# A change to a kernel

A Trainium2 kernel in raw Bass. Each change is traced through the code before it is run; then its result is given, and at the end why.

## The inputs

From the reference program:

~~~python
kernel_name = 'mk_flamingo_gated_d1_seqx_r4_173a1c'
~~~

The reference program's inputs, by name, type and shape:

~~~text
x: float32 [2, 1024, 256]
ctx_1024: float32 [2, 154, 256]
mask_BxS2_bf1: bool [2, 154]
g_xattn: float32 [1]
g_ffn: float32 [1]
L0_xattn_Wq: float32 [256, 256]
L0_xattn_bq: float32 [256]
L0_xattn_Wk: float32 [256, 256]
L0_xattn_bk: float32 [256]
L0_xattn_Wv: float32 [256, 256]
L0_xattn_bv: float32 [256]
L0_xattn_Wo: float32 [256, 256]
L0_xattn_bo: float32 [256]
L0_ffn_Wg: float32 [256, 8]
L0_ffn_W1: float32 [8, 256, 1024]
L0_ffn_b1: float32 [8, 1024]
L0_ffn_W2: float32 [8, 1024, 256]
L0_ffn_b2: float32 [8, 256]
~~~

## The kernel

This version passes the check below. Parts that the changes do not touch are left out, as marked.

~~~python
from contextlib import ExitStack
import concourse.bass as bass
import numpy as np
from concourse import mybir
P = 128
F32, F16, I32, U8 = mybir.dt.float32, mybir.dt.float16, mybir.dt.int32, mybir.dt.uint8
ALU = mybir.AluOpType
ACT = mybir.ActivationFunctionType
AX_X = mybir.AxisListType.X
N_HEADS = 16
TOP_K = 2
EPS = 1e-5
RSQRT_MAGIC = 0x5F3759DF
MASKED = -10000.0
TILES_PER_UNIT = 2
def build(nc, x, ctx, mask, g_xattn, g_ffn, wq, bq, wk, bk, wv, bv, wo, bo, wg, w1, b1, w2, b2, out):
    B, L, D = x.shape
    S = ctx.shape[1]
    E = wg.shape[1]
    F = w1.shape[2]
    N = B * L
    T = N // P
    HD = D // N_HEADS
    VC = 32
    B2_ROWS = 33
    KC = D // P
    NPAIR = N_HEADS // 2
    UT = TILES_PER_UNIT * P
    U = N // UT
    UNITS_PER_BATCH = L // UT
    S2 = S - P
    SP = P + 32
    FC = F // P
    NT = (N * TOP_K + E * (P - 1)) // P
    TAB = (NT + 7) // 8 * 8
    W_CHUNK = 1024
    W_SCALE = 64.0
    PLACES = 8
    LEAD = 3
    EXPERTS_PER_LOAD = 8
    assert D == 256 and HD == 16 and 0 < S2 <= 32 and E == 8
    ROW_ONE = 96
    ROW_MAX = 97
    ROWS = ROW_MAX + N_HEADS
    SCORE_SCALE = 1.0 / float(np.sqrt(HD))
    MASK_ADDEND = MASKED / SCORE_SCALE
    x_t = x.rearrange("b l d -> (b l) d").rearrange("(t p) d -> p t d", p=P)
    out_t = out[0:N, :].rearrange("(t p) d -> p t d", p=P)
    xn2_dram = nc.dram_tensor("xn2_scratch", [N, D], F32).ap()
    xn2_t = xn2_dram.rearrange("(t p) d -> p t d", p=P)
    es = ExitStack()
    with es:
        def sb(name, shape, dt=F32):
            return es.enter_context(nc.sbuf_tensor(name, shape, dt))
        def sem(name):
            return es.enter_context(nc.semaphore(name))
# ... lines 57 to 63 left out
        ident, pad_mask = sb("ident", [P, P]), sb("pad_mask", [P, 1])
        Z = sb("Z", [P, T, E])
# ... lines 66 to 72 left out
            b2_stage = sb("b2_stage", [B2_ROWS, E * D])
# ... lines 74 to 118 left out
            before = sb("before", [P, P], F16)
# ... lines 120 to 146 left out
        bank = [es.enter_context(nc.psum_tensor(f"bank{i}", [P, 512], F32)) for i in range(8)]
        XT_BANKS, Y_BANKS, H_BANKS = bank[4:6], bank[6:8], bank[0:4]
        K_BANKS, V_BANKS = bank[6:8], (bank[3], bank[2])
# ... lines 150 to 153 left out
        kst_zeroed, ident_zeroed, consts_made, select_made = sem("kst_zeroed"), sem("ident_zeroed"), sem("consts_made"), sem("select_made")
# ... lines 155 to 173 left out
        w_high, w_setup_ready = sem("w_high"), sem("w_setup_ready")
        exp_z_made, chosen_made, ranked = sem("exp_z_made"), sem("chosen_made"), sem("ranked")
        at_place_made, tab_filled, tables_made = sem("at_place_made"), sem("tab_filled"), sem("tables_made")
        b2_zeroed, b2_loaded, b2_high, b2_made, x2_stored = sem("b2_zeroed"), sem("b2_loaded"), sem("b2_high"), sem("b2_made"), sem("x2_stored")
        gathered = [sem(f"gathered{i}") for i in range(3)]
        xt_filled, xh_made, xl_made = sem("xt_filled"), sem("xh_made"), sem("xl_made")
        h_filled, gelu_done, hh_made, hl_made = sem("h_filled"), sem("gelu_done"), sem("hh_made"), sem("hl_made")
        h_used, y_made, scattered = sem("h_used"), sem("y_made"), sem("scattered")
        def x_unit(u):
            return X_early[:, 2 * u:2 * u + 2, :] if u < 2 else X_late[:, 2 * u - 4:2 * u - 2, :]
        ITEMS = NPAIR + 2
        FRAMES = range(U + 2)
        def live(u):
            return 0 <= u < U
        A_USES = [("xT", 0), ("xT", 1), ("maxT", 0), ("xT", 2)]
        A_USES += [(k, u + d) for u in FRAMES for k, d in (("xn2T", -2), ("outT", -1), ("attnT", -1), ("maxT", 1), ("xT", 3)) if live(u + d)]
        Q_USES = [("q", 0), ("q", 1), ("q", 2)]
        Q_USES += [(k, u + d) for u in FRAMES for k, d in (("logits", -2), ("outT", -1), ("wo", -1), ("q", 3)) if live(u + d)]
        a_nth = {use: n + 1 for n, use in enumerate(A_USES)}
        q_nth = {use: n + 1 for n, use in enumerate(Q_USES)}
        QST_PER_USE, MAX_PER_USE = 12 * 16, 2 * 16
        KST_SP, KST_POOL = 16 * 8, 16 * 16
        def item_heads(i):
            return ("pair", i - 1 - i // 5) if i % 5 else ("late", i // 5)
        chunks = [(w1[e, k * P:(k + 1) * P, :], *(W1[:, v, e, k * F * 2:(k + 1) * F * 2].bitcast(F16) for v in range(2)))
                  for e in range(E) for k in range(KC)]
        chunks += [(w2[e, k * P:(k + 4) * P, :].rearrange("(c p) d -> p c d", p=P),
                    *(W2[:, v, e, k * D * 2:(k + 4) * D * 2].bitcast(F16) for v in range(2)))
                   for e in range(E) for k in range(0, FC, 4)]
        SETUP_CHUNKS = 4
        W_SLOTS = {u: ((0, 3, 7), (0, 3, 6, 8))[u % 2] if u < U else () for u in FRAMES}
        w_steps = [(u, i) for u in FRAMES for i in W_SLOTS[u]]
        assert len(w_steps) == len(chunks) - SETUP_CHUNKS
        bias_at = {SETUP_CHUNKS - 1: 0, **{SETUP_CHUNKS + w_steps.index((u - 1, W_SLOTS[u - 1][0])): u for u in range(1, U)}}
        def max_items(u, i):
            return [(u + 1, NPAIR + 2 * i + k) for k in range(2)] if i < 4 else [(u + 2, 2 * (i - 6) + k) for k in range(2)] if i >= 6 else []
        def stack_keys(engine, grp, src, rs, landed):
            for r in rs:
                row = 32 * grp + 16 * (r % 2)
                engine.dma_start(kst[row:row + 16, :, r // 2:NPAIR:4, r % 2, 0:S],
                                 src[16 * r:16 * r + 16, :, :, :].rearrange("p b c s -> p (b c) s")).then_inc(landed, 16)
        def send_query_high(engine, v, groups=(0, 2)):
            for grp in groups:
                for r in range(4):
                    engine.dma_start(qst[v % 3][32 * grp:32 * grp + 32, r:NPAIR:4, :],
                                     qh[32 * r:32 * r + 32, :, :]).then_inc(qst_landed[v % 3], 16)
        def send_query_low(engine, v):
            for r in range(4):
                engine.dma_start(qst[v % 3][32:64, r:NPAIR:4, :],
                                 ql[32 * r:32 * r + 32, :, :]).then_inc(qst_landed[v % 3], 16)
        block = es.enter_context(nc.Block())
        @block.sync
        def _(sp):
# ... lines 227 to 235 left out
            stack_keys(sp, 0, kh, range(8), kst_sp_landed)
            sp.wait_ge(select_made, 2)
            sp.wait_ge(mask_row_made, 1)
            for b in range(B):
                sp.dma_start(kst[ROW_ONE:ROW_ONE + 1, b, :, :, 0:S].rearrange("p n a s -> p (n a) s"),
                             mask_h[ROW_ONE:ROW_ONE + 1, b * S:(b + 1) * S].unsqueeze(1).broadcast_to([1, N_HEADS, S])).then_inc(mask_row_landed, 16)
            sp.wait_ge(q_high, 1)
            send_query_high(sp, 0, (2,))
            for u in range(4, U):
                sp.dma_start(x_unit(u), x_t[:, 2 * u:2 * u + 2, :]).then_inc(x_loaded[u], 16)
            def send_maxima(v):
                sp.wait_ge(a_evac, a_nth["maxT", v])
                for j in range(2):
                    sp.dma_start(qst[v % 3][ROW_MAX:ROWS, :, j * P:(j + 1) * P],
                                 negmaxT[16 * j:16 * j + 16, :].unsqueeze(1).broadcast_to([16, NPAIR, P])
                                 ).then_inc(max_landed[v % 3], 16)
            def send_query(v):
                sp.wait_ge(q_high, v + 1)
                if v >= 3:
                    sp.wait_ge(s2_filled, ITEMS * (v - 2))
                send_query_high(sp, v)
                sp.wait_ge(q_free, q_nth["q", v])
                send_query_low(sp, v)
            send_query(1)
            send_maxima(0)
            send_query(2)
            for u in FRAMES:
                if live(u + 1):
                    send_maxima(u + 1)
                if live(u - 1):
                    v = u - 1
                    sp.wait_ge(ln2_done, v + 1)
                    sp.dma_start(xn2_t[:, 2 * v:2 * v + 2, :], xn2[:, :, :]).then_inc(xn2_stored, 16)
                    sp.dma_start(out_t[:, 2 * v:2 * v + 2, :], x_unit(v)).then_inc(x2_stored, 16)
                    if v == 0:
                        sp.dma_start(out[N:N + P, :], X_early[:, 0, :]).then_inc(x2_stored, 16)
                if live(u + 3):
                    send_query(u + 3)
            sp.wait_ge(x2_stored, 16 * (U + 1))
        @block.gpsimd
        def _(pool):
            nc.gpsimd.memset(ident[:, :], 0.0).then_inc(ident_zeroed, 1)
            nc.gpsimd.memset(pad_mask[:, :], 1.0).then_inc(ident_zeroed, 1)
            pool.wait_ge(ident_zeroed, 2)
            nc.gpsimd.affine_select(out=ident[:, :], in_=ident[:, :], compare_op=ALU.not_equal, fill=1.0, base=0,
                                    pattern=[[-1, P]], channel_multiplier=1).then_inc(consts_made, 1)
            for j in range(4):
                pool.wait_ge(consts_made, j + 1)
                part = pad_mask[32 * j:32 * j + 32, :]
                nc.gpsimd.affine_select(out=part, in_=part, compare_op=ALU.is_ge, fill=0.0, base=S2 - 1,
                                        pattern=[[0, 1]], channel_multiplier=-1).then_inc(consts_made, 1)
            pool.wait_ge(consts_made, 5)
            for b in range(B):
                nc.gpsimd.memset(kst[:, b, :, :, :], 0.0).then_inc(kst_zeroed, 1)
            pool.wait_ge(kst_zeroed, B)
            for b in range(B):
                sel = kst[ROW_ONE:ROW_ONE + 32, b, :, :, 0:S].rearrange("p n a s -> p (n a) s")
                nc.gpsimd.affine_select(out=sel, in_=sel, compare_op=ALU.not_equal, fill=1.0, base=-1,
                                        pattern=[[-1, N_HEADS], [0, S]], channel_multiplier=1).then_inc(select_made, 1)
            def load(n):
                src = chunks[n][0]
                dst = W_stage[n % 2][:, :]
                if len(src.shape) == 3:
                    dst = dst.rearrange("p (c d) -> p c d", c=4)
                pool.dma_start(dst, src).then_inc(w_staged[n % 2], 16)
            pool.wait_ge(x_loaded[0], 16)
            load(0)
            pool.wait_ge(kst_zeroed, 2)
            pool.wait_ge(kv_made, 2 * KC - 1)
            stack_keys(pool, 1, kh, range(8), kst_pool_landed)
            pool.wait_ge(kv_made, 2 * KC)
            stack_keys(pool, 2, kl, range(8), kst_pool_landed)
            load(1)
            pool.wait_ge(select_made, B)
            nc.gpsimd.memset(b2_stage[:, :], 0.0).then_inc(b2_zeroed, 1)
            pool.wait_ge(b2_zeroed, 1)
            for n, (_, high, low) in enumerate(chunks):
                if n in bias_at:
                    u = bias_at[n]
                    pool.wait_ge(bo_gated, 1)
                    pool.wait_ge(ln1_done, u + 1)
                    nc.gpsimd.tensor_tensor(x_unit(u), x_unit(u),
                                            bias_o[:, :].unsqueeze(1).broadcast_to([P, 2, D]), ALU.add).then_inc(x_biased, 1)
                if n < SETUP_CHUNKS:
                    pool.wait_ge(w_high, n + 1)
                    nc.gpsimd.tensor_tensor(low, W_stage[n % 2][:, :], high, ALU.subtract).then_inc(w_setup_ready, 1)
                if n + 2 < len(chunks):
                    if n < SETUP_CHUNKS:
                        pool.wait_ge(w_setup_ready, n + 1)
                    else:
                        pool.wait_ge(w_ready, n + 1 - SETUP_CHUNKS)
                    load(n + 2)
            pool.wait_ge(q_free, len(Q_USES))
            pool.wait_ge(xn2_stored, 16 * U)
            nc.gpsimd.memset(ones[:, :], 1.0).then_inc(consts2_made, 1)
            nc.gpsimd.memset(before[:, :], 1.0).then_inc(consts2_made, 1)
            nc.gpsimd.memset(lower[:, :, :], 1.0).then_inc(consts2_made, 1)
            pool.wait_ge(consts2_made, 3)
            nc.gpsimd.affine_select(out=before[:, :], in_=before[:, :], compare_op=ALU.is_gt, fill=0.0, base=0,
                                    pattern=[[1, P]], channel_multiplier=-1).then_inc(consts2_made, 1)
            nc.gpsimd.affine_select(out=lower[:, :, :], in_=lower[:, :, :], compare_op=ALU.is_gt, fill=0.0, base=0,
                                    pattern=[[1, E], [-1, E]], channel_multiplier=0).then_inc(consts2_made, 1)
            exact = dict(allow_small_or_imprecise_dtypes=True)
            nc.gpsimd.iota(iota_slot[:, :], pattern=[[1, P]], base=0, channel_multiplier=0, **exact).then_inc(consts2_made, 1)
            nc.gpsimd.iota(iota_tile[:, :], pattern=[[1, TAB]], base=0, channel_multiplier=0, **exact).then_inc(consts2_made, 1)
            nc.gpsimd.iota(token_no[:, :], pattern=[[0, TOP_K], [P, T]], base=1, channel_multiplier=1, **exact).then_inc(consts2_made, 1)
            nc.gpsimd.iota(spare_row[:, :], pattern=[[0, 1]], base=N + 1, channel_multiplier=1, **exact).then_inc(consts2_made, 1)
            def gather(t):
                if t >= 3:
                    pool.wait_ge(xt_filled, t - 2)
                nc.gpsimd.indirect_dma_start(out=xg[t % 3][:, :], out_offset=None, in_=xn2_dram,
                                             in_offset=bass.IndirectOffsetOnAxis(ap=gather_tab[:, t:t + 1], axis=0)
                                             ).then_inc(gathered[t % 3], 16)
            def scatter(t):
                pool.wait_ge(y_made, t + 1)
                if t >= 1:
                    pool.wait_ge(scattered, 16 * t)
                nc.gpsimd.indirect_dma_start(out=out, out_offset=bass.IndirectOffsetOnAxis(ap=scatter_tab[:, t:t + 1], axis=0),
                                             in_=y_sb[t % 3][:, :], in_offset=None, compute_op=ALU.add).then_inc(scattered, 16)
            pool.wait_ge(tables_made, 1)
            for t in range(5):
                gather(t)
            pool.wait_ge(x2_stored, 16 * (U + 1))
            for t in range(NT):
                if t + 5 < NT:
                    gather(t + 5)
                scatter(t)
            pool.wait_ge(scattered, 16 * NT)
        BIAS_DMAS = 6
        @block.scalar
        def _(act):
            act.dma_start(W_nat[:, 1, :, :], wk.rearrange("(c p) d -> p c d", p=P)).then_inc(wk_loaded, 16)
            act.dma_start(mask_u8[:, :], mask.rearrange("b s -> (b s)").partition_broadcast(P)).then_inc(mask_loaded, 16)
            with nc.allow_non_contiguous_dma(reason="bias columns"):
                act.dma_start(bias_k[:, :], bk.rearrange("(c p) -> p c", p=P)).then_inc(kq_bias_loaded, 16)
                act.dma_start(bias_q[:, :], bq.rearrange("(c p) -> p c", p=P)).then_inc(kq_bias_loaded, 16)
            def weights_high(n):
                if n == E * KC:
                    act.wait_ge(x2_stored, 16 * 3)
                    act.wait_ge(b2_made, 1)
                act.wait_ge(w_staged[n % 2], 16 * (n // 2 + 1))
                ins = nc.scalar.activation(chunks[n][1], W_stage[n % 2][:, :], ACT.Copy, scale=W_SCALE)
                if n < SETUP_CHUNKS:
                    ins = nc.scalar.activation(W_stage[n % 2][:, :], W_stage[n % 2][:, :], ACT.Copy, scale=W_SCALE)
                ins.then_inc(w_high, 1)
            def evacuate_values(v, n):
                act.wait_ge(pv_done, ITEMS * v + 5 * (n + 1))
                if v >= 1:
                    act.wait_ge(q_filled, q_nth["outT", v - 1])
                nc.scalar.activation(outT[:, n, :], PV_BANKS[n][:, :], ACT.Copy).then_inc(pv_evac, 1)
            def evacuate_x(v):
                act.wait_ge(a_filled, a_nth["xT", v])
                if v >= 1:
                    act.wait_ge(q_filled, q_nth["q", v - 1])
                nc.scalar.activation(xnT[:, :, :].rearrange("p c t -> p (c t)"), A_BANK[:, :], ACT.Copy).then_inc(a_evac, 1)
            def query_high(v):
                act.wait_ge(q_filled, q_nth["q", v])
                if v >= 1:
                    act.wait_ge(qst_landed[(v - 1) % 3], QST_PER_USE * ((v - 1) // 3 + 1))
                for c in range(KC):
                    ins = nc.scalar.activation(qh[:, c, :], Q_BANK[:, c * UT:(c + 1) * UT], ACT.Identity, bias=bias_q[:, c:c + 1])
                ins.then_inc(q_high, 1)
            def evacuate_maxima(v):
                act.wait_ge(a_filled, a_nth["maxT", v])
                if v >= 1:
                    act.wait_ge(max_landed[(v - 1) % 3], MAX_PER_USE * ((v - 1) // 3 + 1))
                nc.scalar.activation(negmaxT[:, :], A_BANK[0:2 * N_HEADS, 0:P], ACT.Copy).then_inc(a_evac, 1)
# ... lines 403 to 412 left out
            act.dma_start(b1_nat[:, :], b1.rearrange("e (m p) -> (e m) p", p=P)).then_inc(bias_loaded, 16)
            evacuate_x(0)
            act.wait_ge(kq_bias_loaded, 32)
            query_high(0)
            act.wait_ge(q_high, 1)
            send_query_high(act, 0, (0,))
# ... lines 419 to 423 left out
            act.wait_ge(bias_loaded, 16 * BIAS_DMAS)
            nc.scalar.activation(tanh_g[:, :], gates[:, :], ACT.Tanh).then_inc(tanh_made, 1)
            evacuate_x(1)
            query_high(1)
            weights_high(0)
            act.wait_ge(b1_turned, 1)
            nc.scalar.activation(b1T[:, :, :].bitcast(F32).rearrange("p e m -> p (e m)"), bank[0][:, 0:E * FC], ACT.Copy).then_inc(b1_made, 1)
            act.wait_ge(b2_zeroed, 1)
            for row in (0, B2_ROWS - 1):
                act.dma_start(b2_stage[row:row + 1, :], b2.rearrange("e d -> (e d)").unsqueeze(0)).then_inc(b2_loaded, 16)
            weights_high(1)
            evacuate_maxima(0)
            evacuate_x(2)
            query_high(2)
            weights_high(2)
            weights_high(3)
            for u in FRAMES:
                for i in range(ITEMS):
                    if live(u):
                        g = ITEMS * u + i
                        act.wait_ge(s2_filled, g + 1)
                        if g >= 3:
                            act.wait_ge(pv_done, g - 2)
                        nc.scalar.activation(probs[:, g % 3, :, :].rearrange("p a t -> p (a t)"), S2_BANKS[g % 2][:, :],
                                             ACT.Exp, scale=SCORE_SCALE).then_inc(exp_done, 1)
                    if u == 0 and i == 4:
                        act.wait_ge(b2_loaded, 32)
                        nc.scalar.activation(b2x[:, :, :].bitcast(F16).rearrange("p e d -> p (e d)"), b2_stage[:, :], ACT.Copy, scale=W_SCALE).then_inc(b2_high, 1)
                    if i == 0 and live(u - 1):
                        evacuate_values(u - 1, 1)
                    if i == 0 and live(u - 2):
                        v = u - 2
                        act.wait_ge(a_filled, a_nth["xn2T", v])
                        act.wait_ge(q_filled, q_nth["wo", v])
                        nc.scalar.activation(xn2T[:, :, :, :].rearrange("p j c t -> p (j c t)"), A_BANK[:, :], ACT.Copy).then_inc(a_evac, 1)
                    if i == 4 and live(u - 1):
                        v = u - 1
                        act.wait_ge(a_filled, a_nth["attnT", v])
# ... lines 462 to 468 left out
                    if i == 6 and live(u + 3):
                        evacuate_x(u + 3)
                    if i == 8 and live(u + 3):
                        query_high(u + 3)
                    if i in W_SLOTS[u]:
                        weights_high(SETUP_CHUNKS + w_steps.index((u, i)))
            act.wait_ge(q_free, len(Q_USES))
            act.wait_ge(xn2_stored, 16 * U)
            nc.scalar.activation(exp_z[:, :, :], Z[:, :, :], ACT.Exp, scale=-1.0).then_inc(exp_z_made, 1)
            def to_high(t):
                act.wait_ge(xt_filled, t + 1)
                if t >= 3:
                    act.wait_ge(h_filled, 2 * (t - 2))
                nc.scalar.activation(xh[t % 3][:, :], XT_BANKS[t % 2][:, 0:KC * P], ACT.Copy).then_inc(xh_made, 1)
            act_expert = [act.alloc_register(f"act_expert{t}") for t in range(TAB)]
            def load_experts(t):
                act.reg_load(act_expert[t:t + EXPERTS_PER_LOAD], expert_col[0:1, t:t + EXPERTS_PER_LOAD])
# ... lines 486 to 509 left out
        def _(dve):
            steps = [0]
            def step(ins):
                steps[0] += 1
                ins.then_inc(dve_step, 1)
                dve.wait_ge(dve_step, steps[0])
# ... lines 516 to 519 left out
            def row_moments(src, stats, mv, var, rstd, half_bits):
                for j in range(2 * len(src)):
                    ins = nc.vector.bn_stats(stats[:, j, :], src[j // 2][:, j % 2, :])
                step(ins)
                for j in range(2 * len(src)):
                    ins = nc.vector.bn_aggr(mv[:, j, :], stats[:, j, :])
                step(ins)
                step(nc.vector.tensor_scalar(var[:, :], mv[:, :, 1], EPS, None, ALU.add))
                step(nc.vector.tensor_scalar(half_bits[:, :], var[:, :].bitcast(I32), 1, None, ALU.logical_shift_right))
                nc.vector.tensor_scalar(var[:, :], var[:, :], -0.5, None, ALU.mult)
                step(nc.vector.tensor_scalar(rstd[:, :].bitcast(I32), half_bits[:, :], -1, RSQRT_MAGIC, ALU.mult, ALU.add))
            def refine_rstd(times, var, rstd, newton):
                for _ in range(times):
                    step(nc.vector.tensor_tensor(newton[:, :], rstd[:, :], rstd[:, :], ALU.mult))
                    step(nc.vector.tensor_tensor(newton[:, :], newton[:, :], var[:, :], ALU.mult))
                    step(nc.vector.scalar_tensor_tensor(out=rstd[:, :], in0=newton[:, :], scalar=1.5, in1=rstd[:, :], op0=ALU.add, op1=ALU.mult))
            def normalise(dst, src, mv, rstd):
                for j in range(2):
                    ins = nc.vector.tensor_scalar(dst[:, j, :], src[:, j, :], mv[:, j, 0:1], rstd[:, j:j + 1], ALU.subtract, ALU.mult)
                return ins
            def layernorm1(v):
                if v >= 1:
                    dve.wait_ge(q_filled, q_nth["q", v - 1])
                normalise(xn, x_unit(v), mv1[:, 2 * v:2 * v + 2, :], rstd1[:, 2 * v:2 * v + 2]).then_inc(ln1_done, 1)
            def weigh_values(j, src):
                values = src[:, :].rearrange("p (h c) -> p h c", c=VC)
                step(nc.vector.reciprocal(recip[:, j, :].unsqueeze(2), values[:, :, HD:HD + 1]))
                return nc.vector.tensor_tensor(attn[:, j, :].rearrange("p (h d) -> p h d", h=N_HEADS), values[:, :, 0:HD],
                                               recip[:, j, :].unsqueeze(2).broadcast_to([P, N_HEADS, HD]), ALU.mult)
            def first_norm(units):
                for u in units:
                    dve.wait_ge(x_loaded[u], 16)
                tiles = slice(2 * units[0], 2 * units[-1] + 2)
                row_moments([x_unit(u) for u in units], stats1[:, tiles, :], mv1[:, tiles, :], var1[:, tiles], rstd1[:, tiles], half_bits1[:, tiles])
                refine_rstd(3, var1[:, tiles], rstd1[:, tiles], newton1[:, tiles])
            def query_low(v):
                dve.wait_ge(q_high, v + 1)
                if v >= 1:
                    dve.wait_ge(qst_landed[(v - 1) % 3], QST_PER_USE * ((v - 1) // 3 + 1))
                for c in range(KC):
                    ins = nc.vector.scalar_tensor_tensor(out=ql[:, c, :], in0=Q_BANK[:, c * UT:(c + 1) * UT], scalar=bias_q[:, c:c + 1],
                                                         in1=qh[:, c, :], op0=ALU.add, op1=ALU.subtract)
                ins.then_inc(q_free, 1)
            def reduce_maxima(v, n):
                g = 2 * NPAIR * v + n
                dve.wait_ge(s1_filled, g + 1)
                nc.vector.reduce_max(rowmax[:, 2 * n:2 * n + 2],
                                     S1_BANKS[g % 2][:, 0:2 * S].rearrange("p (a s) -> p a s", a=2),
                                     AX_X).then_inc(rowmax_done, 1)
            def negate_maxima(v):
                dve.wait_ge(rowmax_done, 2 * NPAIR * (v + 1))
                if v >= 1:
                    dve.wait_ge(a_filled, a_nth["maxT", v - 1])
                nc.vector.tensor_scalar(negmax[:, :], rowmax[:, :], -1.0, None, ALU.mult).then_inc(negmax_done, 1)
            def weights_low(n):
                if n == E * KC:
                    dve.wait_ge(kst_late_made, 1)
                if n == len(chunks) - 4:
                    dve.wait_ge(pv_done, ITEMS * UNITS_PER_BATCH)
                dve.wait_ge(w_high, n + 1)
                _, high, low = chunks[n]
                nc.vector.scalar_tensor_tensor(out=low, in0=W_stage[n % 2][:, :], scalar=W_SCALE, in1=high,
                                               op0=ALU.mult, op1=ALU.subtract).then_inc(w_ready, 1)
            dve.wait_ge(ctx_turned, 2)
            nc.vector.tensor_copy(ctxT[:, :, 1, 0:S], bank[1][:, 0:KC * SP].rearrange("p (c s) -> p c s", c=KC)[:, :, 0:S]).then_inc(ctxT1_made, 1)
            dve.wait_ge(mask_loaded, 16)
            step(nc.vector.tensor_copy(mask_f[:, :], mask_u8[:, :]))
            first_norm([0])
            layernorm1(0)
            dve.wait_ge(kq_bias_loaded, 32)
            for c in range(KC):
                dve.wait_ge(kv_filled, c + 1)
                step(nc.vector.scalar_tensor_tensor(out=kf[:, :, c, :], in0=K_BANKS[c][:, 0:B * S].rearrange("p (b s) -> p b s", b=B),
                                                    scalar=bias_k[:, c:c + 1], in1=mask_f[:, :].rearrange("p (b s) -> p b s", b=B),
                                                    op0=ALU.add, op1=ALU.mult))
                nc.vector.tensor_copy(kh[:, :, c, :], kf[:, :, c, :]).then_inc(kv_made, 1)
                dve.wait_ge(kv_made, 2 * c + 1)
                nc.vector.tensor_tensor(kl[:, :, c, :], kf[:, :, c, :], kh[:, :, c, :], ALU.subtract).then_inc(kv_made, 1)
            row = slice(ROW_ONE, ROW_ONE + 1)
            nc.vector.tensor_scalar(mask_h[row, :], mask_f[row, :], -MASK_ADDEND, MASK_ADDEND, ALU.mult, ALU.add).then_inc(mask_row_made, 1)
            dve.wait_ge(ctxT0_made, 1)
            dve.wait_ge(ctxT1_made, 1)
            nc.vector.tensor_copy(ctxT_late[:, :, :, :, :].rearrange("p k b j s -> p (k b) j s"),
                                  ctxT[:, :, :, P:SP].rearrange("p k b s -> p (k b) s").unsqueeze(2).broadcast_to([P, KC * B, 4, SP - P])
                                  ).then_inc(ctx_late_made, 1)
            query_low(0)
            for b in range(B):
                nc.vector.memset(v_b[b][:, :, :, :], 0.0)
                ins = nc.vector.memset(v_a[b][:, :, :], 0.0)
            step(ins)
            first_norm([1, 2, 3])
            layernorm1(1)
            for b in range(B):
                nc.vector.memset(v_a[b][:, :, HD:HD + 1], 1.0)
            dve.wait_ge(consts_made, 5)
            for j in range(4):
                for b in range(B):
                    nc.vector.tensor_copy(v_b[b][32 * j:32 * j + 32, :, j, HD:HD + 1],
                                          pad_mask[32 * j:32 * j + 32, :].unsqueeze(1).broadcast_to([32, 4, 1]))
            for n in range(2 * NPAIR):
                if n == NPAIR:
                    query_low(1)
                reduce_maxima(0, n)
            negate_maxima(0)
            layernorm1(2)
            dve.wait_ge(tanh_made, 1)
            nc.vector.tensor_scalar(bias_o[:, :], bias_o[:, :], tanh_g[:, 0:1], None, ALU.mult).then_inc(bo_gated, 1)
            step(nc.vector.tensor_scalar(bias_v_pad[:, :], bias_v[:, :], pad_mask[:, 0:1], None, ALU.mult))
            dve.wait_ge(kv_filled, 3)
            for b in range(B):
                ins = nc.vector.tensor_tensor(v_a[b][:, :, 0:HD], V_BANKS[0][:, b * D:(b + 1) * D].rearrange("p (h d) -> p h d", h=N_HEADS),
                                              bias_v[:, :].rearrange("p (h d) -> p h d", h=N_HEADS), ALU.add)
            ins.then_inc(v_made, 1)
            dve.wait_ge(kv_filled, 4)
            for b in range(B):
                for j in range(4):
                    rows = slice(32 * j, 32 * j + 32)
                    ins = nc.vector.scalar_tensor_tensor(
                        out=v_b[b][rows, :, j, 0:HD],
                        in0=V_BANKS[1][rows, b * D:(b + 1) * D].rearrange("p (q j d) -> p q j d", q=4, j=4)[:, :, j, :],
                        scalar=pad_mask[rows, 0:1],
                        in1=bias_v_pad[rows, :].rearrange("p (q j d) -> p q j d", q=4, j=4)[:, :, j, :],
                        op0=ALU.mult, op1=ALU.add)
            ins.then_inc(v_made, 1)
            dve.wait_ge(kst_sp_landed, KST_SP)
            dve.wait_ge(kst_pool_landed, KST_POOL)
            dve.wait_ge(mask_row_landed, 16 * B)
            for b in range(B):
                ins = nc.vector.tensor_copy(kst_late[b][:, :, :].rearrange("p n (a s) -> p (n a) s", a=2),
                                            kst[:, b, :, :, P:SP].rearrange("p n a s -> p (n a) s"))
            ins.then_inc(kst_late_made, 1)
            for n in range(NPAIR):
                reduce_maxima(1, n)
            query_low(2)
            for u in FRAMES:
                for i in range(ITEMS):
                    for v, n in max_items(u, i):
                        if live(v):
                            reduce_maxima(v, n)
                    if u == 0 and i == 5:
                        first_norm(list(range(4, U)))
                    if u == 1 and i == 0:
                        last = slice(B2_ROWS - 1, B2_ROWS)
                        b2_low = b2x[last, :, :].bitcast(F16).rearrange("p e d -> p (e d)")
                        step(nc.vector.memset(b2_rows[:, :], 0.0))
                        nc.vector.memset(b2_rows[0:1, :], 1.0)
                        nc.vector.memset(b2_rows[last, :], 1.0)
                        dve.wait_ge(b2_high, 1)
                        nc.vector.scalar_tensor_tensor(out=b2_low, in0=b2_stage[last, :], scalar=W_SCALE, in1=b2_low,
                                                       op0=ALU.mult, op1=ALU.subtract).then_inc(b2_made, 1)
                    if i == 1 and live(u - 2):
                        v = u - 2
# ... lines 672 to 683 left out
                    if i == 4 and live(u + 3):
                        layernorm1(u + 3)
                    if i == 5 and live(u - 1):
                        v = u - 1
# ... lines 688 to 701 left out
                    if i == 8 and live(u + 3):
                        query_low(u + 3)
                    if i >= 1 and i - 1 in W_SLOTS[u]:
                        weights_low(SETUP_CHUNKS + w_steps.index((u, i - 1)))
            dve.wait_ge(exp_z_made, 1)
            step(nc.vector.tensor_scalar(exp_z[:, :, :], exp_z[:, :, :], 1.0, None, ALU.add))
# ... lines 708 to 739 left out
            M = TOP_K * T
# ... lines 741 to 744 left out
            for n in range(0, M, PLACES):
                nc.vector.tensor_tensor(at_place[:, n:n + PLACES, :], place_f[:, n:n + PLACES].unsqueeze(2).broadcast_to([P, PLACES, P]),
                                        iota_slot[:, :].unsqueeze(1).broadcast_to([P, PLACES, P]), ALU.is_equal).then_inc(at_place_made, 1)
            step(nc.vector.tensor_tensor(past[:, :, :], iota_tile[0:1, :].unsqueeze(2).broadcast_to([1, TAB, E]),
                                    tile_end[0:1, :].unsqueeze(1).broadcast_to([1, TAB, E]), ALU.is_ge))
# ... lines 750 to 758 left out
            def to_low(t):
                dve.wait_ge(xh_made, t + 1)
                nc.vector.tensor_tensor(xl[t % 3][:, :], XT_BANKS[t % 2][:, 0:KC * P], xh[t % 3][:, :], ALU.subtract).then_inc(xl_made, 1)
            def split_h(s):
                dve.wait_ge(gelu_done, s + 1)
                if s >= 4:
                    dve.wait_ge(h_used, s - 3)
                nc.vector.tensor_copy(hh[s % 4][:, :], h32[s % 4][:, :]).then_inc(hh_made, 1)
                dve.wait_ge(hh_made, s + 1)
                nc.vector.tensor_tensor(hl[s % 4][:, :], h32[s % 4][:, :], hh[s % 4][:, :], ALU.subtract).then_inc(hl_made, 1)
            def weigh_y(t):
                dve.wait_ge(h_used, 2 * t + 2)
                if t >= 3:
                    dve.wait_ge(scattered, 16 * (t - 2))
                nc.vector.tensor_scalar(y_sb[t % 3][:, :], Y_BANKS[t % 2][:, 0:D], gate_tab[:, t:t + 1], None, ALU.mult).then_inc(y_made, 1)
# ... lines 774 to 783 left out
        def _(pe):
            pe.wait_ge(consts_made, 1)
            pe.wait_ge(ctx_loaded, 32)
            for b in range(B):
# ... lines 788 to 791 left out
            def turn_weights(which, dst):
                for c in range(KC):
                    for o in range(KC):
                        ins = nc.tensor.transpose(dst[:, c * D + o * P:c * D + (o + 1) * P], W_nat[:, which, o, c * P:(c + 1) * P], ident[:, :])
                ins.then_inc(w_turned, 1)
# ... lines 797 to 808 left out
            def a_use(kind, v):
                n = a_nth[kind, v]
                if n >= 2:
                    pe.wait_ge(a_evac, n - 1)
            def q_use(kind, v):
                n = q_nth[kind, v]
                if n >= 2:
                    pe.wait_ge(q_free, n - 1)
            def softmax_v(g):
                u, i = divmod(g, ITEMS)
                kind, n = item_heads(i)
                b = u // UNITS_PER_BATCH
                pe.wait_ge(exp_done, g + 1)
                if i == 0 and u == 0:
                    pe.wait_ge(v_made, 2)
                if i % 5 == 0 and u >= 1:
                    pe.wait_ge(pv_evac, 2 * u - 1 + i // 5)
                for a in range(2):
                    rhs = probs[:, g % 3, a, :]
                    if kind == "pair":
                        q, j = divmod(2 * n + a, 4)
                        dst, lhs = PV_BANKS[q // 2][VC * j:VC * (j + 1), q % 2 * UT:(q % 2 + 1) * UT], v_a[b][:, 2 * n + a, :]
                    else:
                        dst, lhs = PV_BANKS[n][:, a * UT:(a + 1) * UT], v_b[b][:, 2 * n + a, :, :].rearrange("p j c -> p (j c)")
                    ins = nc.tensor.matmul(dst, lhs, rhs, start=(i % 5 == 0 and a == 0), stop=(i % 5 == 4), skip_group_check=True)
                ins.then_inc(pv_done, 1)
            def max_scores(v, n):
                b = v // UNITS_PER_BATCH
                g = 2 * NPAIR * v + n
                j, p = divmod(n, NPAIR)
                if n == 0:
                    pe.wait_ge(qst_landed[v % 3], QST_PER_USE * (v // 3 + 1))
                    if v == 0:
                        pe.wait_ge(kst_sp_landed, KST_SP)
                        pe.wait_ge(kst_pool_landed, KST_POOL)
                        pe.wait_ge(mask_row_landed, 16 * B)
                        pe.wait_ge(kv_made, 2 * KC)
                if g >= 2:
                    pe.wait_ge(rowmax_done, g - 1)
                nc.tensor.matmul(S1_BANKS[g % 2][:, 0:2 * S].rearrange("p (a s) -> p a s", a=2), qst[v % 3][0:ROW_MAX, p, j * P:(j + 1) * P],
                                 kst[0:ROW_MAX, b, p, :, 0:S], start=True, stop=True).then_inc(s1_filled, 1)
            def turn_values(j, dst):
                for q in range(4):
                    ins = nc.tensor.transpose(dst[:, q * P:(q + 1) * P], outT[:, q // 2, q % 2 * UT + j * P:q % 2 * UT + (j + 1) * P], ident[:, :])
                return ins
            def turn_x(v):
                a_use("xT", v)
                pe.wait_ge(ln1_done, v + 1)
                for c in range(KC):
                    for j in range(2):
                        ins = nc.tensor.transpose(A_BANK[:, c * UT + j * P:c * UT + (j + 1) * P], xn[:, j, c * P:(c + 1) * P], ident[:, :])
                ins.then_inc(a_filled, 1)
            def query(v):
                q_use("q", v)
                pe.wait_ge(a_evac, a_nth["xT", v])
                for c in range(KC):
                    for k in range(KC):
                        ins = nc.tensor.matmul(Q_BANK[:, c * UT:(c + 1) * UT], WT_qo[:, 0, k, c * P:(c + 1) * P], xnT[:, k, :], start=(k == 0), stop=(k == KC - 1))
                ins.then_inc(q_filled, 1)
            def turn_maxima(v):
                a_use("maxT", v)
                pe.wait_ge(negmax_done, v + 1)
                nc.tensor.transpose(A_BANK[0:2 * N_HEADS, 0:P], negmax[:, :], ident[:, :]).then_inc(a_filled, 1)
            turn_x(0)
            pe.wait_ge(wT_made, 2)
            query(0)
            pe.wait_ge(wv_loaded, 16)
            turn_weights(2, bank[0])
            pe.wait_ge(wo_loaded, 16)
            turn_weights(3, bank[1])
            turn_x(1)
            query(1)
            pe.wait_ge(bias_loaded, 16 * BIAS_DMAS)
            pe.wait_ge(wT_made, 3)
            nc.tensor.transpose(bank[0][:, 0:E * FC], b1_nat[:, :], ident[0:E * FC, 0:E * FC]).then_inc(b1_turned, 1)
            for n in range(2 * NPAIR):
                max_scores(0, n)
            turn_maxima(0)
            for b in range(B):
                for k in range(KC):
                    ins = nc.tensor.matmul(V_BANKS[0][:, b * D:(b + 1) * D], ctxT[:, k, b, 0:P], WT_kv[:, 1, k, :], start=(k == 0), stop=(k == KC - 1))
            ins.then_inc(kv_filled, 1)
            pe.wait_ge(ctx_late_made, 1)
            for b in range(B):
                for k in range(KC):
                    ins = nc.tensor.matmul(V_BANKS[1][:, b * D:(b + 1) * D], ctxT_late[:, k, b, :, :].rearrange("p j s -> p (j s)"),
                                           WT_kv[:, 1, k, :], start=(k == 0), stop=(k == KC - 1))
            ins.then_inc(kv_filled, 1)
            turn_x(2)
            query(2)
            for n in range(NPAIR):
                max_scores(1, n)
            for u in FRAMES:
                for i in range(ITEMS):
                    if i == 0 and live(u - 1):
                        softmax_v(ITEMS * u - 1)
                    if live(u):
                        g = ITEMS * u + i
                        b = u // UNITS_PER_BATCH
                        kind, n = item_heads(i)
                        if g >= 2:
                            pe.wait_ge(exp_done, g - 1)
                        if i == 0:
                            pe.wait_ge(max_landed[u % 3], MAX_PER_USE * (u // 3 + 1))
# ... lines 913 to 917 left out
                        if kind == "pair":
                            for a in range(2):
                                ins = nc.tensor.matmul(dst[:, a * UT:(a + 1) * UT], kst[0:ROWS, b, n, a, 0:P], qst[u % 3][0:ROWS, n, :],
                                                       start=True, stop=True)
                        else:
                            for p in range(4 * n, 4 * n + 4):
                                half, q = p % 2, (p // 2) % 2
                                ins = nc.tensor.matmul(dst[64 * half:64 * half + 64, q * UT:(q + 1) * UT], kst_late[b][0:ROWS, p, :],
                                                       qst[u % 3][0:ROWS, p, :], start=True, stop=True)
                        ins.then_inc(s2_filled, 1)
                    maxima = [item for item in max_items(u, i) if live(item[0])]
                    for v, n in maxima[0:1]:
                        max_scores(v, n)
                    if i >= 1 and live(u):
                        softmax_v(ITEMS * u + i - 1)
                    for v, n in maxima[1:2]:
                        max_scores(v, n)
                    if i == 0 and live(u - 2):
                        v = u - 2
                        a_use("xn2T", v)
                        pe.wait_ge(ln2_done, v + 1)
                        for j in range(2):
                            for c in range(KC):
                                ins = nc.tensor.transpose(A_BANK[:, (j * KC + c) * P:(j * KC + c + 1) * P], xn2[:, j, c * P:(c + 1) * P], ident[:, :])
                        ins.then_inc(a_filled, 1)
                    if i == 1 and live(u - 2):
                        v = u - 2
                        q_use("logits", v)
                        pe.wait_ge(a_evac, a_nth["xn2T", v])
                        for j in range(2):
# ... lines 948 to 975 left out
                    if i == 6 and live(u + 3):
                        turn_x(u + 3)
                    if i == 7 and live(u + 3):
                        query(u + 3)
            pe.wait_ge(consts2_made, 5)
            pe.wait_ge(chosen_made, 1)
# ... lines 982 to 994 left out
            def turn(t):
                pe.wait_ge(gathered[t % 3], 16 * (t // 3 + 1))
                if t >= 2:
                    pe.wait_ge(xl_made, t - 1)
                for c in range(KC):
                    ins = nc.tensor.transpose(XT_BANKS[t % 2][:, c * P:(c + 1) * P], xg[t % 3][:, c * P:(c + 1) * P], ident[:, :])
                ins.then_inc(xt_filled, 1)
            pe_expert = [pe.alloc_register(f"pe_expert{t}") for t in range(TAB)]
            def load_experts(t):
                pe.reg_load(pe_expert[t:t + EXPERTS_PER_LOAD], expert_col[0:1, t:t + EXPERTS_PER_LOAD])
            def w1_at(e, m):
                aps = [W1[:, v, bass.ds(e, 1), (c * F + m * P) * 2:(c * F + (m + 1) * P) * 2].bitcast(F16).rearrange("p o f -> p (o f)")
                       for c in range(KC) for v in range(2)]
                for ap in aps:
                    pe.lower_ap(ap, for_matmul_weights=True)
                return aps
            def b2_at(e):
                row = b2x[:, bass.ds(e, 1), :].bitcast(F16).rearrange("p o d -> p (o d)")
                pe.lower_ap(row)
                return row
            def w2_at(e, m):
                both = [W2[:, v, bass.ds(e, 1), m * D * 2:(m + 1) * D * 2].bitcast(F16).rearrange("p o d -> p (o d)") for v in range(2)]
                for ap in both:
                    pe.lower_ap(ap)
                return both
# ... lines 1020 to 1050 left out
            pe.wait_ge(b2_made, 1)
            pe.wait_ge(w_setup_ready, SETUP_CHUNKS)
            pe.wait_ge(w_ready, len(chunks) - SETUP_CHUNKS)
            pe.wait_ge(tables_made, 1)
            load_experts(0)
# ... lines 1056 to 1075 left out
_INS = ["x", "ctx_1024", "mask_BxS2_bf1", "g_xattn", "g_ffn", "L0_xattn_Wq", "L0_xattn_bq", "L0_xattn_Wk", "L0_xattn_bk",
        "L0_xattn_Wv", "L0_xattn_bv", "L0_xattn_Wo", "L0_xattn_bo", "L0_ffn_Wg", "L0_ffn_W1", "L0_ffn_b1", "L0_ffn_W2", "L0_ffn_b2"]
def kernel(**inputs):
# ... lines 1079 to 1084 left out
    for name in _INS:
# ... lines 1086 to 1089 left out
        args.append(nc.dram_tensor(f"in_{name}", a.shape, _mybir.dt.from_np(a.dtype), kind="ExternalInput").ap())
    B, L, D = inputs["x"].shape
    args.append(nc.dram_tensor("out_rows", (B * L + P, D), _mybir.dt.float32, kind="ExternalOutput").ap())
# ... lines 1093 to 1096 left out
~~~

## The check

Each version is built for the chip and then run in the instruction-level simulator with its race detector on. The run must end, and the outputs must be finite and agree with the reference within bounds. A version can fail by a data race, a semaphore race, a deadlock, NaN or inf, wrong values, a read of memory that it has not written, or a refusal by the build. The simulator fills memory that was never written with NaN and refuses most reads of bytes that still belong to an earlier tile. The race detector takes semaphore waits and drains, with what follows from them, as order. Queue order serves between TensorE's matmuls and transposes, except in the row-tile case below; on another engine it does not order a compute instruction's write after an earlier compute instruction's read, whatever the distance. It also counts as data races, when nothing orders them, two engines on one PSUM bank and 32-partition quadrant, reads included; two matmuls from different row tiles of one tiling mode into one bank and quadrant; and two Pool instructions in which different Q7 cores both read or both write the same 16 partitions, the cores being counted from each operand's start partition. A wait on an engine's compute instruction covers its earlier compute instructions. Most reads of SBUF or PSUM bytes last written under another tensor's name are refused, padding included.

## Change 1, to the kernel above

~~~diff
--- before.py
+++ after.py
@@ -200,12 +200,14 @@
         chunks += [(w2[e, k * P:(k + 4) * P, :].rearrange("(c p) d -> p c d", p=P),
                     *(W2[:, v, e, k * D * 2:(k + 4) * D * 2].bitcast(F16) for v in range(2)))
                    for e in range(E) for k in range(0, FC, 4)]
-        SETUP_CHUNKS = 4
-        W_SLOTS = {u: ((0, 3, 7), (0, 3, 6, 8))[u % 2] if u < U else () for u in FRAMES}
+        SETUP_CHUNKS, FIRST_FRAME_CHUNKS = 7, (1, 4, 6, 8)
+        W_SLOTS = {u: ((0, 3, 7), (0, 3, 6, 8))[u % 2] if 1 <= u < U else () for u in FRAMES}
         w_steps = [(u, i) for u in FRAMES for i in W_SLOTS[u]]
         assert len(w_steps) == len(chunks) - SETUP_CHUNKS
-        bias_at = {SETUP_CHUNKS - 1: 0, **{SETUP_CHUNKS + w_steps.index((u - 1, W_SLOTS[u - 1][0])): u for u in range(1, U)}}
+        bias_at = {SETUP_CHUNKS - 3: 0, SETUP_CHUNKS - 1: 1, **{SETUP_CHUNKS + w_steps.index((u - 1, W_SLOTS[u - 1][0])): u for u in range(2, U)}}
         def max_items(u, i):
+            if u == 0 and i < 4:
+                return [(1, 4 * i + k) for k in range(4)]
             return [(u + 1, NPAIR + 2 * i + k) for k in range(2)] if i < 4 else [(u + 2, 2 * (i - 6) + k) for k in range(2)] if i >= 6 else []
         def stack_keys(engine, grp, src, rs, landed):
             for r in rs:
@@ -258,8 +260,9 @@
                 send_query_low(sp, v)
             send_query(1)
             send_maxima(0)
-            send_query(2)
             for u in FRAMES:
+                if u == 0:
+                    send_query(2)
                 if live(u + 1):
                     send_maxima(u + 1)
                 if live(u - 1):
@@ -298,6 +301,9 @@
                 if len(src.shape) == 3:
                     dst = dst.rearrange("p (c d) -> p c d", c=4)
                 pool.dma_start(dst, src).then_inc(w_staged[n % 2], 16)
+            pool.wait_ge(select_made, B)
+            nc.gpsimd.memset(b2_stage[:, :], 0.0).then_inc(b2_zeroed, 1)
+            pool.wait_ge(b2_zeroed, 1)
             pool.wait_ge(x_loaded[0], 16)
             load(0)
             pool.wait_ge(kst_zeroed, 2)
@@ -306,9 +312,6 @@
             pool.wait_ge(kv_made, 2 * KC)
             stack_keys(pool, 2, kl, range(8), kst_pool_landed)
             load(1)
-            pool.wait_ge(select_made, B)
-            nc.gpsimd.memset(b2_stage[:, :], 0.0).then_inc(b2_zeroed, 1)
-            pool.wait_ge(b2_zeroed, 1)
             for n, (_, high, low) in enumerate(chunks):
                 if n in bias_at:
                     u = bias_at[n]
@@ -433,10 +436,7 @@
                 act.dma_start(b2_stage[row:row + 1, :], b2.rearrange("e d -> (e d)").unsqueeze(0)).then_inc(b2_loaded, 16)
             weights_high(1)
             evacuate_maxima(0)
-            evacuate_x(2)
-            query_high(2)
             weights_high(2)
-            weights_high(3)
             for u in FRAMES:
                 for i in range(ITEMS):
                     if live(u):
@@ -446,7 +446,13 @@
                             act.wait_ge(pv_done, g - 2)
                         nc.scalar.activation(probs[:, g % 3, :, :].rearrange("p a t -> p (a t)"), S2_BANKS[g % 2][:, :],
                                              ACT.Exp, scale=SCORE_SCALE).then_inc(exp_done, 1)
-                    if u == 0 and i == 4:
+                    if u == 0 and i in FIRST_FRAME_CHUNKS:
+                        weights_high(SETUP_CHUNKS - 4 + FIRST_FRAME_CHUNKS.index(i))
+                    if u == 0 and i == 2:
+                        evacuate_x(2)
+                    if u == 0 and i == 3:
+                        query_high(2)
+                    if u == 0 and i == 6:
                         act.wait_ge(b2_loaded, 32)
                         nc.scalar.activation(b2x[:, :, :].bitcast(F16).rearrange("p e d -> p (e d)"), b2_stage[:, :], ACT.Copy, scale=W_SCALE).then_inc(b2_high, 1)
                     if i == 0 and live(u - 1):
@@ -582,6 +588,17 @@
                                                op0=ALU.mult, op1=ALU.subtract).then_inc(w_ready, 1)
             dve.wait_ge(ctx_turned, 2)
             nc.vector.tensor_copy(ctxT[:, :, 1, 0:S], bank[1][:, 0:KC * SP].rearrange("p (c s) -> p c s", c=KC)[:, :, 0:S]).then_inc(ctxT1_made, 1)
+            for b in range(B):
+                nc.vector.memset(v_b[b][:, :, :, :], 0.0)
+                ins = nc.vector.memset(v_a[b][:, :, :], 0.0)
+            step(ins)
+            for b in range(B):
+                nc.vector.memset(v_a[b][:, :, HD:HD + 1], 1.0)
+            dve.wait_ge(consts_made, 5)
+            for j in range(4):
+                for b in range(B):
+                    nc.vector.tensor_copy(v_b[b][32 * j:32 * j + 32, :, j, HD:HD + 1],
+                                          pad_mask[32 * j:32 * j + 32, :].unsqueeze(1).broadcast_to([32, 4, 1]))
             dve.wait_ge(mask_loaded, 16)
             step(nc.vector.tensor_copy(mask_f[:, :], mask_u8[:, :]))
             first_norm([0])
@@ -603,25 +620,13 @@
                                   ctxT[:, :, :, P:SP].rearrange("p k b s -> p (k b) s").unsqueeze(2).broadcast_to([P, KC * B, 4, SP - P])
                                   ).then_inc(ctx_late_made, 1)
             query_low(0)
-            for b in range(B):
-                nc.vector.memset(v_b[b][:, :, :, :], 0.0)
-                ins = nc.vector.memset(v_a[b][:, :, :], 0.0)
-            step(ins)
-            first_norm([1, 2, 3])
+            first_norm([1])
             layernorm1(1)
-            for b in range(B):
-                nc.vector.memset(v_a[b][:, :, HD:HD + 1], 1.0)
-            dve.wait_ge(consts_made, 5)
-            for j in range(4):
-                for b in range(B):
-                    nc.vector.tensor_copy(v_b[b][32 * j:32 * j + 32, :, j, HD:HD + 1],
-                                          pad_mask[32 * j:32 * j + 32, :].unsqueeze(1).broadcast_to([32, 4, 1]))
             for n in range(2 * NPAIR):
-                if n == NPAIR:
+                if n == 12:
                     query_low(1)
                 reduce_maxima(0, n)
             negate_maxima(0)
-            layernorm1(2)
             dve.wait_ge(tanh_made, 1)
             nc.vector.tensor_scalar(bias_o[:, :], bias_o[:, :], tanh_g[:, 0:1], None, ALU.mult).then_inc(bo_gated, 1)
             step(nc.vector.tensor_scalar(bias_v_pad[:, :], bias_v[:, :], pad_mask[:, 0:1], None, ALU.mult))
@@ -648,14 +653,16 @@
                 ins = nc.vector.tensor_copy(kst_late[b][:, :, :].rearrange("p n (a s) -> p (n a) s", a=2),
                                             kst[:, b, :, :, P:SP].rearrange("p n a s -> p (n a) s"))
             ins.then_inc(kst_late_made, 1)
-            for n in range(NPAIR):
-                reduce_maxima(1, n)
-            query_low(2)
             for u in FRAMES:
                 for i in range(ITEMS):
                     for v, n in max_items(u, i):
                         if live(v):
                             reduce_maxima(v, n)
+                    if u == 0 and i == 0:
+                        first_norm([2, 3])
+                        layernorm1(2)
+                    if u == 0 and i == 4:
+                        query_low(2)
                     if u == 0 and i == 5:
                         first_norm(list(range(4, U)))
                     if u == 1 and i == 0:
@@ -876,12 +883,13 @@
             turn_weights(2, bank[0])
             pe.wait_ge(wo_loaded, 16)
             turn_weights(3, bank[1])
-            turn_x(1)
-            query(1)
             pe.wait_ge(bias_loaded, 16 * BIAS_DMAS)
             pe.wait_ge(wT_made, 3)
             nc.tensor.transpose(bank[0][:, 0:E * FC], b1_nat[:, :], ident[0:E * FC, 0:E * FC]).then_inc(b1_turned, 1)
+            turn_x(1)
             for n in range(2 * NPAIR):
+                if n == 6:
+                    query(1)
                 max_scores(0, n)
             turn_maxima(0)
             for b in range(B):
@@ -894,10 +902,6 @@
                     ins = nc.tensor.matmul(V_BANKS[1][:, b * D:(b + 1) * D], ctxT_late[:, k, b, :, :].rearrange("p j s -> p (j s)"),
                                            WT_kv[:, 1, k, :], start=(k == 0), stop=(k == KC - 1))
             ins.then_inc(kv_filled, 1)
-            turn_x(2)
-            query(2)
-            for n in range(NPAIR):
-                max_scores(1, n)
             for u in FRAMES:
                 for i in range(ITEMS):
                     if i == 0 and live(u - 1):
@@ -930,8 +934,12 @@
                         max_scores(v, n)
                     if i >= 1 and live(u):
                         softmax_v(ITEMS * u + i - 1)
-                    for v, n in maxima[1:2]:
+                    for v, n in maxima[1:]:
                         max_scores(v, n)
+                    if u == 0 and i == 1:
+                        turn_x(2)
+                    if u == 0 and i == 2:
+                        query(2)
                     if i == 0 and live(u - 2):
                         v = u - 2
                         a_use("xn2T", v)
~~~

### Trace

1. The hunks, in order.
- Constants: `SETUP_CHUNKS` 4→7, `FIRST_FRAME_CHUNKS`, no `W_SLOTS` in frame 0, new `bias_at`, and `max_items` giving four items each at u=0, i<4.
- SP: `send_query(2)` moves to the head of frame 0.
- Pool: the `b2_stage` memset moves ahead of `load(0)`.
- ACT: `evacuate_x(2)`, `query_high(2)` and `weights_high(3)` leave the prologue. Frame 0 gets chunks 3..6 at i=1,4,6,8, x at i=2, query at i=3 and `b2_high` at i=6.
- DVE: the `v_a`/`v_b` fills move up, `first_norm` is split into [1] and [2,3], `query_low(1)` sits at n=12, and `layernorm1(2)` and `query_low(2)` move into frame 0.
- PE: the b1 transpose comes before `turn_x(1)`, `query(1)` at n=6, `turn_x(2)` at i=1, `query(2)` at i=2, and `maxima[1:]` is used.

2. Do the counts agree? `W_CHUNK` 1024 fits F=1024, so FC=8 and there are 16+16=32 chunks. The old code had 28 steps: with U=8, four even frames of 3 and four odd frames of 4. The new code has odd frames 4×4=16 and even frames 2,4,6 giving 9, so 25 = 32−7. The assert holds. Frame 1, i=0 was chunk 4+3=7 and is 7+0=7 now, so frames 1 onward keep their chunk numbers. Chunk 16 stays at (3,6), with its `x2_stored` and `b2_made` waits.

3. `bias_at` is {4:0, 6:1, 7:2, 11:3, ...}; the keys are distinct. At chunk 6 Pool writes `x_unit(1)` after `ln1_done` ≥ 2, which follows `first_norm([1])` and `layernorm1(1)` on DVE. Unit 2 waits for 3, signalled in frame 0. Could `first_norm([2, 3])` read biased unit 3? Its bias waits for `ln1_done` 4, which comes later on DVE. Closed.

4. The weight handoff. For n<7, ACT signals `w_high` after scaling the stage, Pool waits `w_high, n + 1`, writes low, and waits `w_setup_ready, n + 1` before `load(n + 2)`. Chunk 8 refills stage 0 after chunk 6's subtract. For n=7, Pool waits `w_ready` 1, from `weights_low(7)` at frame 1, i=1. ACT demand: chunks 0,1,2 in the prologue, 3 at i=1, 4 at i=4, 5 at i=6, 6 at i=8. Loads 3,4,5,6 follow Pool iterations 1,2,3,4. Iteration 4 needs `w_high` 5 (i=4), before i=8 wants load 6. Load 7 needs iteration 5 and `w_high` 6, given at i=6. No cycle. PE's final waits become 7 and 25, both reached.

5. Prologue order. PE runs the b1 transpose, `turn_x(1)`, then max items 0..5, then `query(1)`. The transpose waits for `wT_made` 3; its producer is among left-out lines. `turn_x(1)` needs `a_evac` 1 and `ln1_done` 2. ACT's `evacuate_x(1)` then needs `a_filled` 2, and `query_high(1)` needs `q_filled` 2. Max items 0..5 need `rowmax_done` up to 4, which DVE supplies before its n=12 stop. `query_low(1)` waits for `q_high` 2, and PE passes n=6 with DVE at or before n=6, so no cycle forms. Items 12..15 wait on DVE, which resumes after ACT. `evacuate_maxima(0)` comes afterwards. ACT's earlier `weights_high(1)` needs `load(1)`, which follows `kv_made` 4 and depends on no later ACT work.

6. The A and Q use orders. A: xT0, xT1, maxT0, xT2, maxT1, xT3. PE issues xT2 at frame 0, i=1, waiting for `a_evac` 3 from the ACT prologue. Whether maxT1 follows is in left-out lines, which come after ACT's i=4 test and PE's i=1 block. Q: q0, q1, q2, q3; `query(2)` waits for `q_free` 2 and `a_evac` 4. The orders agree.

7. Frame 0 by hand.
- i=0: PE does scores 0 and unit 1 items 0..3; DVE reduces them, runs `first_norm([2, 3])`, and `layernorm1(2)` waits for `q_filled` 2, done before frames.
- i=1: PE does score 1, item 4, `softmax_v(0)`, items 5..7 (item 7 is g=23 and needs `rowmax_done` 22, six unit 1 reductions), then `turn_x(2)` with `ln1_done` 3.
- i=2: ACT exponentiates g=2, whose score precedes `query(2)` on PE, then evacuates x. PE's `query(2)` then runs.
- i=3: ACT's exponent needs `s2_filled` 4, issued after `query(2)`; `query_high(2)` needs `q_filled` 3 and `qst_landed[1]` 192. SP's `send_query(1)` supplies those after `q_free` 2.
- i=4: DVE `query_low(2)` has `q_high` 3, and `layernorm1(3)` has `q_filled` 3.
- i=6: PE's `max_scores(2,0)` waits for `qst_landed[2]`, sent by SP before `send_maxima(1)`.
Could SP's `send_query(2)` block unit 0's maxima? `send_maxima(0)` precedes it. No deadlock.

8. Item coverage: frame 0 gives unit 1 items 0..15 once, and unit 2 items 0..7 at i=6..9; frame 1 gives unit 2 items 8..15. Both PE and DVE keep g order, so each S1 bank alternates under `rowmax_done, g - 1`.

9. Write after read on DVE: `negate_maxima(0)` reads `rowmax`, and `reduce_maxima(1, 0)` writes it. Between them stands `step(nc.vector.tensor_scalar(bias_v_pad...` with its wait, which covers the earlier read. `layernorm1` rewrites `xn` only after `q_filled`, which follows the transposes through `a_evac`. `qh` and `ql` are rewritten only after all twelve `qst` DMAs landed. Q_BANK is rewritten after `q_free` 2, with DVE's read itself after `q_high`, so ACT's read is covered too.

10. The moved fills. `v_b` and `v_a` zeros end in `step(ins)`, before the ones and the `pad_mask` copies; `consts_made` 5 precedes the copies. The later value writes follow that step as well, and PE reads after `v_made` 2. Columns do not meet between ones and values. All are SBUF writes legal on VectorE.

11. `b2_stage` is zeroed after `select_made`; ACT's row DMAs wait for `b2_zeroed`, and `b2_high` waits for `b2_loaded` 32. It no longer follows `kv_made`. Do `b2_stage` or `v_a`/`v_b` overlay bytes used in the early prologue? Most of the allocation lines are left out, and no printed line shows such an overlay. It stays an open risk, not a finding.

12. PSUM: the b1 transpose writes bank 0 behind `wT_made` 3, as before. The Trainium skill's PSUM page bars two engines from one bank and quadrant at once. Max scores wait for `kv_made` 4, which closes K bank reads. Most of the first score's waits lie in left-out lines and are untouched.

13. Forecast: no printed line produces a fault. The riskiest printed move is `query(2)` and `layernorm1(2)` in frame 0, closed by `a_evac` 4, `q_free` 2 and `q_filled` 2. The remaining doubt is overlap of the early fills, which would be a data race. A pass is expected.

Verdict before the run: it passes the check (chance of passing: 77 in 100).

### Result

The version passed the check.

## Why change 1 passed

A near version failed with a data race:

~~~text
RaceCondition: Single-core race (core 0)
READ(W_stage1) without proper synchronization with prior op WRITE(W_stage1) which is Activation instruction #45, but this READ is only synchronized with Activation instructions through #42.
Prior Instruction I-813 : ACT Activation out=[dt.float32@W_stage1_set:[[1024, 128], [1, 1024]]] in=[dt.float32@W_stage1_set:[[1024, 128], [1, 1024]], 0, 64, 0] func=ActivationFunctionType.Copy  update:S[w_high]++1
[cut]
~~~

From that version to this one:

~~~diff
--- before.py
+++ after.py
@@ -201,9 +201,9 @@
                     *(W2[:, v, e, k * D * 2:(k + 4) * D * 2].bitcast(F16) for v in range(2)))
                    for e in range(E) for k in range(0, FC, 4)]
-        SETUP_CHUNKS = 4
-        W_SLOTS = {u: ((0, 3, 7), (0, 3, 6, 8))[u % 2] if u < U else () for u in FRAMES}
+        SETUP_CHUNKS, FIRST_FRAME_CHUNKS = 7, (1, 4, 6, 8)
+        W_SLOTS = {u: ((0, 3, 7), (0, 3, 6, 8))[u % 2] if 1 <= u < U else () for u in FRAMES}
         w_steps = [(u, i) for u in FRAMES for i in W_SLOTS[u]]
         assert len(w_steps) == len(chunks) - SETUP_CHUNKS
-        bias_at = {SETUP_CHUNKS - 1: 0, **{SETUP_CHUNKS + w_steps.index((u - 1, W_SLOTS[u - 1][0])): u for u in range(1, U)}}
+        bias_at = {SETUP_CHUNKS - 3: 0, SETUP_CHUNKS - 1: 1, **{SETUP_CHUNKS + w_steps.index((u - 1, W_SLOTS[u - 1][0])): u for u in range(2, U)}}
         def max_items(u, i):
             if u == 0 and i < 4:
@@ -447,6 +447,6 @@
                         nc.scalar.activation(probs[:, g % 3, :, :].rearrange("p a t -> p (a t)"), S2_BANKS[g % 2][:, :],
                                              ACT.Exp, scale=SCORE_SCALE).then_inc(exp_done, 1)
-                    if u == 0 and i == 1:
-                        weights_high(3)
+                    if u == 0 and i in FIRST_FRAME_CHUNKS:
+                        weights_high(SETUP_CHUNKS - 4 + FIRST_FRAME_CHUNKS.index(i))
                     if u == 0 and i == 2:
                         evacuate_x(2)
~~~

The count that could most easily break is `w_high`. Pool subtracts chunk n after `pool.wait_ge(w_high, n + 1)`, so ACT must signal in chunk order. After chunks 0, 1 and 2 in the prologue, frame 0's only weight work is `weights_high(SETUP_CHUNKS - 4 + FIRST_FRAME_CHUNKS.index(i))`: chunks 3, 4, 5, 6 at i=1, 4, 6, 8. Frame 0 of `W_SLOTS` is empty. The fourth increment is therefore chunk 3's, issued after its in-place scaling.

The near version kept `SETUP_CHUNKS = 4` and slots (0, 3, 7) in frame 0, but ran `weights_high(3)` at i=1. Chunk 4 at i=0 came first and gave `w_high` its fourth increment. Pool's wait for 4 could pass before chunk 3 was scaled. From i=0 on, ACT issues chunk 4's copy, the next Exp, chunk 3's high copy and its in-place scaling. That spacing matches #42 through #45, the last being the named write of `W_stage1`. The reader's line is cut; it is likely Pool's `nc.gpsimd.tensor_tensor(low, W_stage[n % 2][:, :], high, ALU.subtract)`.

In the kernel before the change, `weights_high(3)` stood ahead of all frames. The deciding rule, that a counting wait is met by any increment, comes from the code and is confirmed by the message.

The trace in hindsight. The forecast was right. Step 4 decided it: it lists chunks 0, 1, 2, then 3 at i=1, 4 at i=4, 5 at i=6 and 6 at i=8, which is the order Pool's waits need. It tested that list only for a cycle and never asked whether a later chunk's increment could meet an earlier wait; step 13 named another move as riskiest. Step 5 is loose on one point: items 12 and 13 need only `rowmax_done` 11 and 12, which DVE supplies before `query_low(1)`, so only items 14 and 15 wait for DVE to resume after ACT; its finding of no cycle stands. Steps 5 and 6 leaned on left-out lines for the `wT_made` producer and the maxT1 place; step 12 did so for the first score's waits and, unstated, for which banks S1 uses. Step 11's doubt about overlays of the early fills is settled for the checker by the pass; on a chip it is not run.

To carry over. When a change moves producer steps that share one counting semaphore, list the increments in issue order and check that the n-th still belongs to the item whose consumer waits for n.
